# A change to a kernel

A Trainium2 kernel in raw Bass. Each change is traced through the code before it is run; then its result is given, and at the end why.

## The inputs

From the reference program:

~~~python
kernel_name = 'mk_adj_resnorm_d4_adj_64_c667c9'
~~~

The reference program's inputs, by name, type and shape:

~~~text
x: float32 [8, 2048, 64]
adj: float32 [2048, 2048]
L0_gnn_embedding: float32 [2048, 16]
L0_gnn_weight: float32 [16, 3, 64, 64]
L0_gnn_bias: float32 [16, 64]
L1_gnn_a: float32 [128, 1]
L2_gnn_W: float32 [64, 64]
L2_gnn_b: float32 [64]
L3_gnn_intervention_value: float32 [1, 64]
L3_gnn_W1: float32 [64, 128]
L3_gnn_b1: float32 [64]
L3_gnn_W2: float32 [64, 64]
L3_gnn_b2: float32 [64]
~~~

## The kernel

This version passes the check below. Parts that the changes do not touch are left out, as marked.

~~~python
import numpy as np
import concourse.bass as bass
from concourse import mybir
from contextlib import ExitStack
F32 = mybir.dt.float32
F16 = mybir.dt.float16
F8 = mybir.dt.float8e4
I32 = mybir.dt.int32
ALU = mybir.AluOpType
ACT = mybir.ActivationFunctionType
AX = mybir.AxisListType
RED = bass.bass_isa.ReduceOp
# ... lines 13 to 15 left out
N = 2048
NC = 4
# ... lines 18 to 25 left out
cSG, cISG, cKG = 36, 40, 44
# ... lines 27 to 42 left out
def ending(n, s, jj):
    i, b = ENDS[s]
    return 2 * (n % 2) + i, b + jj
def place(p, c, j):
    return 16 * (p - 1) + (4 * c + j if p == 1 else 8 * (c // 2) + PAIR_UNITS.index((c % 2, j)))
# ... lines 48 to 54 left out
def middle_order():
    after = {}
    def at(u, t, *steps):
        after.setdefault((u, t), []).extend(steps)
    for c in range(NC):
        for j in range(4):
            at(4 * c + j + 1, 1, ("sq", 0, c, j))
        u = 4 * c + 4
        at(u, 2, ("var", 0, c))
# ... lines 64 to 69 left out
        for j in range(4):
            at(u + 2, j, ("addrow", c, j))
            at(u + 2, j + 1, ("sq", 1, c, j))
        at(u + 3, 0, ("var", 1, c))
# ... lines 74 to 102 left out
def last_order(after):
# ... lines 104 to 109 left out
    for c in range(NC):
        for j in range(4):
            at(4 * c + j + 3, ("W", c, j))
            at(4 * c + j + 4, ("sq", 2, c, j))
        k = 4 * c + 7
        at(k, ("var", 2, c))
# ... lines 116 to 122 left out
    at(4, ("rows",))
    for it in range(NT):
        at(6 + 2 * it, ("chk", it))
        at(7 + 2 * it, ("sgn", it))
    at(24, ("gmax", 1, 0))
    at(25, ("gcol", 1, 0), ("step", 1, 0))
    at(27, *take(4, 0, "X11", "X12"))
    at(28, cut(4, 0, "X11"), cut(4, 0, "X12"), *take(4, 0, "X21", "X22"))
    at(29, *mixes(4, 0, 1, 3, 2), cut(4, 0, "X22"), cut(4, 0, "S2"), *mixes(4, 0, 4), *take(4, 1, "X11", "X22"))
    at(30, cut(4, 0, "S1"), cut(4, 0, "S3"), cut(4, 0, "S4"), cut(4, 1, "X11"), cut(4, 1, "X22"), *take(4, 1, "X12", "X21"))
    at(31, *mixes(4, 1, 1, 3, 2), cut(4, 1, "X12"), cut(4, 1, "S2"), *mixes(4, 1, 4))
    for i in range(64):
        at(8 + i // 3, ("bt", i))
    for k in range(32):
        order += late.pop(k, []) + (pieces("P", k) + [("E", k)] if k else [])
    half = {}
    def on(h, *steps):
        half.setdefault(h, []).extend(steps)
    for k in sorted(late):
        on(2 * (k - 32), *late[k])
    on(1, cut(4, 1, "S1"))
    on(2, cut(4, 1, "S3"), cut(4, 1, "S4"))
    for n in (5, 6, 7):
        h, (p, g) = 14 * (n - 5), divmod(n - 2, 2)
        on(h, ("gmax", p, g))
        on(h + 2, ("gcol", p, g), ("step", p, g), *take(n, 0, "X11"))
        on(h + 3, *take(n, 0, "X12"), cut(n, 0, "X11"))
        on(h + 4, *take(n, 0, "X21"), cut(n, 0, "X12"))
        on(h + 5, *take(n, 0, "X22"))
        on(h + 6, *mixes(n, 0, 1, 3, 2), cut(n, 0, "X22"))
        on(h + 7, cut(n, 0, "S2"), *mixes(n, 0, 4), *take(n, 1, "X11"))
        on(h + 8, cut(n, 0, "S4"), cut(n, 0, "S1"), *take(n, 1, "X22"))
        on(h + 9, cut(n, 1, "X11"))
        on(h + 10, cut(n, 0, "S3"), *take(n, 1, "X12"))
        on(h + 11, cut(n, 1, "X12"), *take(n, 1, "X21"))
        on(h + 12, *mixes(n, 1, 1, 3, 2), cut(n, 1, "X22"))
        on(h + 13, cut(n, 1, "S2"), *mixes(n, 1, 4))
        on(h + 14, cut(n, 1, "S1"))
        on(h + 15, cut(n, 1, "S3"))
        on(h + 16, cut(n, 1, "S4"))
    on(14, ("flags",))
    on(16, ("total",))
# ... lines 165 to 180 stand in the diff
        if h == 28:
            order.append(("branch",))
        order += half.get(h, [])
        if h < 56:
            n, s, jj = 4 + h // 14, h % 14 // 2, h % 2
            if s == 3:
                order.append(("t22", n, jj))
            order += [("M", n, s, 2 * jj)] + between.get(h, []) + [("M", n, s, 2 * jj + 1), ("V", n, s, jj)]
    return order
def block_of(n, jj, what):
    return 2 * (n % 2) + int(what[1]) - 1, 2 * (int(what[2]) - 1) + jj
def take(n, jj, *whats):
    return [("G", n // 2, *block_of(n, jj, w)) for w in whats]
def mixes(n, jj, *which):
    return [("mix", n, jj, f"S{k}") for k in which]
def cut(n, jj, what):
    return "cut", n, jj, what
MIDDLE, _rest = middle_order()
TAIL = last_order(_rest)
_cut = TAIL.index(("branch",))
BEFORE, AFTER = MIDDLE + TAIL[:_cut], TAIL[_cut + 1:]
def gnn_kernel(nc, x_in, at_in, a_in, embt_in, sm_in, bx_in, w0_in, a12_in, w0bb_in, out):
    ctx = ExitStack()
    with ctx:
        def sb(name, shape, dt):
            return ctx.enter_context(nc.sbuf_tensor(name, shape, dt))
        def sem(name):
            return ctx.enter_context(nc.semaphore(name))
        BW = sb("BW", [128, 65536], F8)
        Bm = BW[:, 0:NT * N].rearrange("p (t n) -> p t n", n=N)
        BT = BW[:, NT * N:].rearrange("p (k t n) -> p k t n", k=4, n=N // 2)
        S = sb("S", [128, 2, NT, BC], F16)
        T = sb("T", [128, NC, 2, N], F16)
        X = sb("X", [128, NT, BC], F32)
        R = sb("R", [128, 3, N], F32)
        WZ = sb("WZ", [128, 2, 3, 1024], F16)
        T3 = sb("T3", [128, 3072], F32)
        SM = sb("SM", [128, 1041], F32)
        hat = sb("hat", [128, 2, 6, 128], F16)
        dg = sb("dg", [128, NT, 128], F16)
        i16 = sb("i16", [128, 128], F16)
        ones = sb("ones", [128, 128], F32)
# ... lines 223 to 228 left out
        cs = sb("cs", [128, 56], F32)
# ... lines 230 to 236 left out
        PS = ctx.enter_context(nc.psum_tensor("PS", [128, 4096], F32))
# ... lines 238 to 264 left out
        s_sq, s_red, s_var, s_sd, s_rs = (sem(f"s_{k}") for k in ("sq", "red", "var", "sd", "rs"))
# ... lines 266 to 269 left out
        s_p = sem("s_p")
# ... lines 271 to 274 left out
        s_gt, s_gh, s_gl, s_gm, s_gmx, s_gmc, s_gmr, s_kg = (
# ... lines 276 to 285 left out
        def bank(b):
            return PS[:, b * 512:(b + 1) * 512]
        def col(k):
            return cs[:, k:k + 1]
# ... lines 290 to 298 left out
        def block(j):
            return slice(512 * j, 512 * j + 512)
# ... lines 301 to 311 left out
        half = [flatR[:, 1024 * k:1024 * k + 1024] for k in range(6)]
# ... lines 313 to 323 left out
        ST = T3[:, 2560:2944].rearrange("p (a k n) -> p a k n", a=4, k=3)
# ... lines 325 to 332 left out
        RAW = T[:, 2:4, :, :].rearrange("p c h n -> p (c h n)").bitcast(F32)
        NB = [T[:, 2 + h, 0, 1024:2048].bitcast(F32) for h in range(2)]
# ... lines 335 to 346 left out
        def mask(what, jj):
            i = int(what[1])
            if what[0] == "T":
                return BT[:, i - 1, :, block(jj)]
            return Bm[:, 8 * (i - 1):8 * i, block(2 * (int(what[2]) - 1) + jj)]
        def slot_done(n, s, jj):
            return 32 + 14 * (n - 4) + 2 * s + jj + 1
# ... lines 354 to 361 left out
        def numbers(*kinds):
            return {x: n for n, x in enumerate(y for y in TAIL if y[0] in kinds)}
        GN = {x[1:]: n for x, n in numbers("G").items()}
        MN = numbers("mix")
        CN = {x: n for n, x in enumerate(y for y in TAIL if y[0] == "cut" or y[:2] == ("G", 1))}
        CPN = {x: n for n, x in enumerate(y for y in TAIL if y[0] == "t22" or y[0] == "V" and y[2] in (0, 2))}
        ADN = {x: n for n, x in enumerate(y for y in TAIL if y[0] == "V" and y[2] in (1, 3, 4, 5))}
# ... lines 369 to 372 left out
        def take_rt():
            held = {}
            for x in TAIL:
# ... lines 376 to 378 left out
                elif x[0] == "t22" or x[0] == "V":
# ... lines 380 to 382 left out
                    if s in ENDS:
                        held[buf] = place(x[1] // 2, *ending(x[1], s, jj)) + 1
# ... lines 385 to 387 left out
        def pair_bank(n, s, jj):
            return (2 if s in (1, 3, 5) else 4 if n % 2 == 0 else 0) + jj
# ... lines 390 to 406 left out
        def take_banks():
            held = {1: (s_u1, 12), 2: (s_u1, 11), 3: (s_wmc, 1), 4: (s_nb, 1), 5: (s_nb, 2), 6: (s_wnc, 1), 7: (s_wnc, 2)}
            for steps, banks in ((HEAD, (3, 4, 5, 6, 7)), (MIDDLE, (1,)), (TAIL, (3, 4, 5, 6, 7))):
# ... lines 410 to 416 left out
                for step in steps:
                    kind = step[0]
                    if kind == "M":
                        m, s, q = step[1:]
                        if s == 0 and q == 0:
                            banks = (6, 7, *((0, 1) if m % 2 == 0 else (4, 5)))
                            for k in range(30, 32) if m == 4 else ():
                                held[product_bank(k)] = (s_gt, k - 15)
                            if m == 4:
                                held[2] = (s_gt, 14)
                        elif s == 4 and q == 2:
                            banks = (6, 7)
                        if q % 2 == 0:
                            x = pair_bank(m, s, q // 2)
# ... lines 431 to 439 left out
                    elif kind == "F":
                        done = (s_y3, order3(*step[1:]) + 1)
                    elif kind == "G":
                        done = (s_ut, GN[step[1:]] + 1)
                    elif kind == "gcol":
                        done = (s_gmr, 2 * (step[1] - 1) + step[2] + 1)
                    elif kind == "total":
                        done = (s_tot, 2)
                    elif kind == "t22":
                        done = (s_cp, CPN[step] + 1)
                    else:
                        continue
                    b = banks[n % len(banks)]
                    n += 1
                    aux_bank[step] = b
                    aux_free[step] = held[b]
                    held[b] = done
        def order3(c, j):
            return place(3, c, j) - 32
        def after_slot(n, s, jj):
            if s in (0, 2):
                return s_cp, CPN["V", n, s, jj] + 1
            if s == 6:
                return s_gt, 16 + 2 * (n - 4) + jj + 1
            return s_ad, ADN["V", n, s, jj] + 1
        def product_bank(k):
            return k % 3
        take_banks()
        def product_free(k):
            if k < 3:
                return (unit_free["P", 0], last_of_1, (s_za, 3 * (last_round(2) + 1)))[k]
            return (s_zl, k - 2) if k < 19 else (s_gt, k - 18)
        last_of_1 = [({"dx": s_dx, "t1": s_t1e, "mean": s_msum}[x[0]], x[1] + 1)
                     for x in MIDDLE if aux_bank.get(x) == 1][-1]
        SQN, SQPREV, VARN, RSN = {}, {}, {}, {}
        def norm_key(x):
            return (3, *x[1:3]) if x[0][-1] == "3" else x[1:]
        def number_norms():
            held = {}
            for x in MIDDLE + TAIL:
                if x[0] == "sq":
                    buf = 0 if x[1] < 2 else 2 * x[1] - 3 + len([y for y in SQN if y[0] == x[1]]) % 2
# ... lines 482 to 500 stand in the diff
            if L == 3:
                return ST[:, 2 + order3(c, j) // 2 % 2, k, 8 * (j % 2):8 * (j % 2) + 8 * m]
            return ST[:, (c % 2) + (2 if L == 1 else 0), k, :]
        def sync_head(e):
            def tiles_of_x(k):
                t = XGROUPS[k]
                e.dma_start(X[:, t, :], xr[:, t, :]).then_inc(s_x[k], 16)
            def pair(m):
                if m >= 3:
                    e.wait_ge(s_bm, 2 * m - 4)
                h, t = divmod(2 * m, NT)
                e.dma_start(flatR[:, 2048 * (m % 3):2048 * (m % 3) + 2048].rearrange("p (t i) -> p t i", t=2),
                            atr[:, h, t:t + 2, :]).then_inc(s_ring[m % 3], 16)
            tiles_of_x(0)
            e.dma_start(half[0], atr[:, 0, 0, :]).then_inc(s_half, 16)
            e.dma_start(half[1], atr[:, 0, 1, :]).then_inc(s_ring[0], 16)
            tiles_of_x(1)
            e.dma_start(w0, w0_in).then_inc(s_w0, 16)
            tiles_of_x(2)
            pair(1)
            tiles_of_x(3)
            pair(2)
            pair(3)
            e.dma_start(SM[:, :], sm_in).then_inc(s_small, 16)
            e.dma_start(BX, bx_in.rearrange("p (k n) -> p k n", n=128)).then_inc(s_bx, 16)
            tiles_of_x(4)
            pair(4)
            pair(5)
            for h in range(2):
                e.dma_start(T3[64 * h:64 * h + D, 0:1024 + C], embt_in[D * h:D * h + D, :]).then_inc(s_embed, 16)
            tiles_of_x(5)
            for m in range(6, NT):
                pair(m)
            e.wait_ge(s_zp, 8 * NT)
            for it in range(NT):
                if it:
                    e.wait_ge(s_sign, it)
                e.dma_start(rowt, ar[it]).then_inc(s_land, 16)
        def sync_fast(e):
            for u, (c, j) in enumerate(x[1:] for x in TAIL if x[0] == "out"):
                e.wait_ge(s_n[3], u + 1)
                e.dma_start(orr[:, c, 4 * j:4 * j + 4, :], xpart(c, j)).then_inc(s_out, 16)
# ... lines 543 to 552 left out
        def by_weight(e, o, c, j, kind):
            for k in range(4):
                t = 4 * j + k
                ok = o[:, 128 * k:128 * k + 128]
                th, tl = T[:, c, 0, 128 * t:128 * t + 128], T[:, c, 1, 128 * t:128 * t + 128]
# ... lines 558 to 561 left out
        def beside(e, o, c, j, kd, alone=False, on=False):
            e.matmul(o, hat[:, 0, kd, :], T[:, c, 0, block(j)], start=alone, stop=False, skip_group_check=on)
            e.matmul(o, hat[:, 0, kd, :], T[:, c, 1, block(j)], start=False, stop=False, skip_group_check=on)
            return e.matmul(o, hat[:, 1, kd, :], T[:, c, 0, block(j)], start=False, stop=True, skip_group_check=on)
        def quarter(e, o, c, j, q, last=True):
            for t in range(4 * q, 4 * q + 4):
                for h in range(2):
                    m = e.matmul(o, stile(h, t, c), Bm[:, t, block(j)], start=(t == 0 and h == 0),
# ... lines 570 to 593 left out
        def pe_t1(e, step):
# ... lines 595 to 598 left out
            for k in range(4):
                t = 4 * j + k
                e.matmul(o[:, 128 * k:128 * k + 128], T[:, c, 0, 128 * t:128 * t + 128], i16[:, :], start=True, stop=False)
                m = e.matmul(o[:, 128 * k:128 * k + 128], T[:, c, 1, 128 * t:128 * t + 128], i16[:, :], start=False, stop=True)
            m.then_inc(s_t1m, 1)
        def tensor_head(e):
            for jt in range(NT):
                e.wait_ge(s_bm, jt + 1)
                e.wait_ge(s_xhi, jt + 1)
                if jt < NT - 1:
                    for h in range(2):
                        if h:
                            e.wait_ge(s_xlo, jt + 1)
                        for c in range(NC):
                            for j in range(2):
                                e.matmul(bank(2 * c + j), stile(h, jt, c), Bm[:, jt, block(j)],
                                         start=(jt == 0 and h == 0), stop=False)
                else:
                    e.wait_ge(s_xlo, jt + 1)
                    for c in range(NC):
                        for j in range(2):
                            e.matmul(bank(2 * c + j), stile(0, jt, c), Bm[:, jt, block(j)], start=False, stop=False)
                            e.matmul(bank(2 * c + j), stile(1, jt, c), Bm[:, jt, block(j)], start=False,
# ... lines 622 to 655 left out
        def tensor_steps(e, steps):
            for step in steps:
# ... lines 658 to 666 left out
                elif kind == "Z":
# ... lines 668 to 674 left out
                    halves = ([DX[:, c % 2, h, k0] for h in range(2)], [T[:, c, h, k0] for h in range(2)],
                              [U2[:, u % 3, h, 128 * t:128 * t + 128] for h in range(2)])
                    for g in range(2):
# ... lines 678 to 684 left out
                        for i in range(9):
                            kd, part = divmod(i, 3)
                            zh, wh = ((0, 0), (0, 1), (1, 0))[part]
                            for q in range(2):
                                r = slice(64 * q, 64 * q + 64)
                                m = e.matmul(bank(b0 + q), halves[kd][zh][r, :], WZ[r, wh, kd, block(g)],
# ... lines 691 to 696 left out
                elif kind == "P":
# ... lines 698 to 718 left out
                    m.then_inc(s_p, 1)
                elif kind == "M":
# ... lines 721 to 723 left out
                    o, b = bank(pair_bank(n, s, jj)), mask(by, jj)
# ... lines 725 to 736 left out
                    if q % 2 == 1:
                        if last:
                            m = beside(e, o, *ending(n, s, jj), 1, on=s > 1)
                        m.then_inc(s_p, 1)
                elif kind == "t22":
                    n, jj = step[1:]
                    beside(e, pe_aux(e, step), *ending(n, 4, jj), 1, True).then_inc(s_t2, 1)
# ... lines 744 to 758 left out
                elif kind == "G":
# ... lines 760 to 764 left out
                    else:
                        e.wait_ge(s_gl, place(p - 1, c, j) + 1)
# ... lines 767 to 773 left out
                elif kind == "F":
                    c, j = step[1:]
                    o = pe_aux(e, step)
                    e.wait_ge(s_gl, place(3, c, j) + 1)
# ... lines 778 to 814 left out
        def act_e1(e, n):
# ... lines 816 to 822 left out
            e.activation(T[:, c, 0, block(j)], bank(b), ACT.Copy, scale=1.0 / EDGE).then_inc(s_u1h, 1)
# ... lines 824 to 828 left out
        def act_dx(e, u):
# ... lines 830 to 835 left out
            e.activation(DX[:, c % 2, 0, block(j)], bank(aux_bank["dx", u]), ACT.Copy,
# ... lines 837 to 842 left out
        def scalar_steps(e, steps):
            def fn(o, i, f, **kw):
                return e.activation(o, i, f, **kw)
            for step in steps:
# ... lines 847 to 849 left out
                elif kind == "dx":
                    act_dx(e, step[1])
                elif kind == "t1":
                    act_t1(e, step[1])
                elif kind == "E2":
                    act_e2(e, step[1])
                elif kind == "scales" and step[1] == 0:
                    e.wait_ge(s_xc, NT)
                    e.wait_ge(s_hs, 2)
                    for t in range(2):
                        fn(hat[:, 0, t:4:2, :], BD[:, t::2, :], ACT.Copy,
                           scale=cs[:, cRho64 + t:cRho64 + t + 1]).then_inc(s_hh, 1)
                elif kind == "Z":
                    u, t = step[1:]
                    c, j = divmod(u, 4)
                    n4, it = 4 * u + t, 4 * j + t
                    if n4:
                        e.wait_ge(s_ab, n4)
                    for g in range(2):
                        e.wait_ge(s_acc[0], 5 * n4 + (3, 5)[g])
                        e.wait_ge(s_acc[1], 5 * n4 + (2, 5)[g])
                        ps = zpair(2 * n4 + g)
                        for d in range(DV, 8):
                            fn(grid(AT[:, 3 * g + d - DV, :]), ps[:, :, d, :], ACT.Copy,
                               scale=emb[:, it, 8 * g + d:8 * g + d + 1]).then_inc(s_za, 1)
                elif kind == "sq":
                    L, c, j = step[1:]
                    u = 4 * c + j
                    if L == 0:
                        e.wait_ge(s_add, 4 * u + 4)
                    else:
                        e.wait_ge((None, s_y1, s_y2, s_y3)[L], (order3(c, j) if L == 3 else u) + 1)
                    if L == 3 and summed_by_act(c, j):
                        r = order3(c, j) // 2
                        if r >= 2:
                            e.wait_ge(s_rs, RSN[first_of(*ORDER3[2 * r - 4])] + 1)
                            e.wait_ge(s_sq, SQN[L, c, j])
                        o, q = four(sq_buf(L, c, j)), st_part(L, c, j, 0)
                        for i in range(8):
                            t, d = i // 2, slice(64 * (i % 2), 64 * (i % 2) + 64)
                            m = fn(o[:, t, d], X[:, 4 * j + t, 128 * c + d.start:128 * c + d.stop], ACT.Square, accum_out=q[:, i:i + 1])
                        m.then_inc(s_sq, 1)
# ... lines 892 to 903 stand in the diff
                    e.wait_ge(s_neg, step[1] + 1)
                    fn(ROW[:, 1, :], ROW[:, 1, :], ACT.Exp).then_inc(s_exp, 1)
                elif kind == "split":
                    c, j = step[1:]
                    e.wait_ge(s_p2, 4 * c + 4)
                    e.wait_ge(s_n[1], 4 * c + j + 1)
                    fn(spart(0, c, j), xpart(c, j), ACT.Copy).then_inc(s_sh, 1)
                elif kind == "E":
                    k = step[1]
                    p, u = divmod(k, 16)
                    c, j = divmod(u, 4)
                    e.wait_ge(s_p, k + 1)
                    if p == 0:
                        fn(T[:, c, 0, block(j)], bank(product_bank(k)), ACT.Copy, scale=1.0 / EDGE).then_inc(s_zh, 1)
                    else:
                        if RTW[step] is not None:
                            e.wait_ge(s_gl, RTW[step])
                        e.wait_ge(s_sc, 1)
                        fn(RT[k % 4], bank(product_bank(k)), ACT.Relu, scale=col(cKG0)).then_inc(s_gt, 1)
                elif kind == "V" and step[2] in (0, 2, 6):
                    n, s, jj = step[1:]
                    p, g = divmod(n, 2)
                    e.wait_ge(s_p, slot_done(n, s, jj))
                    e.wait_ge(s_gl, RTW[step])
                    e.wait_ge(s_kg, 2 * (p - 2) + g + 1)
                    o, i = RT[rt_buf(s, jj)], bank(pair_bank(n, s, jj))
                    if s == 6:
                        fn(o, i, ACT.Relu, scale=col(cKG + g)).then_inc(s_gt, 1)
                    else:
                        fn(o, i, ACT.Copy, scale=col(cKG + g)).then_inc(s_cp, 1)
                elif kind == "t22":
                    n, jj = step[1:]
                    e.wait_ge(s_t2, 2 * (n - 4) + jj + 1)
                    e.wait_ge(s_gl, RTW[step])
                    fn(RT[rt_buf(3, jj)], bank(aux_bank[step]), ACT.Copy, scale=col(cKG + n % 2)).then_inc(s_cp, 1)
                elif kind == "cut":
                    n, jj, what = step[1:]
                    if what[0] == "X":
                        e.wait_ge(s_ut, GN[(n // 2, *block_of(n, jj, what))] + 1)
                    else:
                        e.wait_ge(s_mx, MN["mix", n, jj, what] + 1)
                    if what in ("S1", "S2", "S3"):
                        if n > 4:
                            e.wait_ge(s_p, slot_done(n - 1, {"S2": 2, "S1": 3, "S3": 4}[what], 1))
                    elif n >= 6:
                        e.wait_ge(s_p, slot_done(n - 2, [x[0] for x in SLOTS].index(what), 1))
                    else:
                        e.wait_ge(s_p, 16 + 4 * block_of(n, jj, "X21" if what == "S4" else what)[0] + 4)
                    fn(half_of(n, what, 0, jj), four(MADE[what]), ACT.Copy).then_inc(s_uh, 1)
                elif kind == "v0":
                    c, j = step[1:]
                    e.wait_ge(s_p, 4 * c + 4)
# ... lines 956 to 963 left out
                elif kind == "D":
                    c, j = step[1:]
                    e.wait_ge(s_d, 4 * c + j + 1)
                    fn(T[:, c, 0, block(j)], bank(aux_bank[step]), ACT.Copy, scale=1.0 / EDGE).then_inc(s_dh, 1)
# ... lines 968 to 985 left out
        def ts(e, o, i, s1, s2, o1, o2=None):
            if o2 is None:
                return e.tensor_scalar(o, i, s1, None, o1)
            return e.tensor_scalar(o, i, s1, s2, o1, o2)
# ... lines 990 to 997 left out
        def scaled(e, c, j):
            v = xpart(c, j).rearrange("p t (b o) -> p t b o", o=C)
            r = st_part(3, c, j, 2).rearrange("p (t b) -> p t b", b=2).unsqueeze(3).broadcast_to([128, 4, 2, C])
            return e.tensor_tensor(v, v, r, ALU.mult)
        def dve_dx(e, u):
            c, j = divmod(u, 4)
            e.wait_ge(s_dxh, u + 1)
            lo_half(e, DX[:, c % 2, 1, block(j)], bank(aux_bank["dx", u]), DX[:, c % 2, 0, block(j)], s_dx)
# ... lines 1006 to 1016 left out
        def dve_e1(e, n):
# ... lines 1018 to 1020 left out
            lo_half(e, T[:, c, 1, block(j)], bank(b), T[:, c, 0, block(j)], s_u1)
# ... lines 1022 to 1026 left out
        def vector_head(e):
# ... lines 1028 to 1078 left out
            for jt in range(NT):
# ... lines 1080 to 1083 left out
                edges(e, Bm[:, jt, 0:1024], half[jt % 6]).then_inc(s_bm, 1)
# ... lines 1085 to 1087 left out
            for step in HEAD:
                kind = step[0]
                if kind == "R":
                    n = NT + step[1]
                    e.wait_ge(s_ring[n // 2 % 3], 16 * (n // 6 + 1))
                    edges(e, Bm[:, step[1], 1024:2048], half[n % 6]).then_inc(s_bm, 1)
# ... lines 1094 to 1111 left out
                elif kind == "wn":
                    e.wait_ge(s_wn, 1)
                    red(e, cs[:, cNM:cNM + 4], bank(6).rearrange("p (k n) -> p k n", n=128), ALU.max).then_inc(s_wnc, 1)
                    e.wait_ge(s_wn, 2)
                    red(e, cs[:, cW2:cW2 + 2], bank(7)[:, 0:256].rearrange("p (k n) -> p k n", n=128),
                        ALU.max).then_inc(s_wnc, 1)
                    e.wait_ge(s_wnc, 2)
                    vc(ts(e, cs[:, cW2:cW2 + 2], cs[:, cW2:cW2 + 2], 1e-30, 1.0 / 16384, ALU.max, ALU.mult))
                    vc(ts(e, col(cFin), col(cW2), LAM, None, ALU.mult))
                    e.reciprocal(cs[:, cW2:cW2 + 2], cs[:, cW2:cW2 + 2]).then_inc(s_hs, 1)
# ... lines 1122 to 1140 left out
        def vector_steps(e, steps, fc):
            def pair(k):
                return cs[:, k:k + 2]
            def scales_b(qmax):
# ... lines 1145 to 1151 left out
                fc(e.tensor_tensor(col(cHB), cs[:, cNG:cNG + 1], cs[:, cNM:cNM + 1], ALU.add))
# ... lines 1153 to 1158 left out
                fc(ts(e, cs[:, cSG:cSG + 4], ones[:, 0:4], col(cT2), None, ALU.mult))
                fc(ts(e, cs[:, cISG:cISG + 4], ones[:, 0:4], col(cHB), None, ALU.mult))
                fc(e.tensor_copy(col(cFirst), col(cT1)))
            def high(f, c, j, n, largest):
                hi = T[:, c, 0, block(j)]
                ts(e, hi, f, 0.0, None, ALU.max).then_inc(s_gh, 1)
                if largest:
                    e.wait_ge(s_gh, n + 1)
                    red(e, gm[:, c, j:j + 1], hi, ALU.max).then_inc(s_gm, 1)
            def scales_c():
# ... lines 1169 to 1174 left out
                for t in range(2):
                    e.wait_ge(s_hh, 2 + t)
                    stt(e, hat[:, 1, t:4:2, :], BD[:, t::2, :], cs[:, cRho64 + t:cRho64 + t + 1], hat[:, 0, t:4:2, :],
                        ALU.mult, ALU.subtract).then_inc(s_hl, 1)
            for step in steps:
# ... lines 1180 to 1205 left out
                    fc(ts(e, pair(cRho), pair(cNM), 1e-30, 1.0 / 400, ALU.max, ALU.mult))
                    fc(e.reciprocal(pair(cRho), pair(cRho)))
                    fc(ts(e, pair(cRho), pair(cRho), 1.0, None, ALU.min))
                    fc(e.tensor_tensor(pair(cRho), pair(cRho), pair(cRho64), ALU.min))
                    ts(e, pair(cRho64), pair(cRho), EDGE, None, ALU.mult).then_inc(s_hs, 1)
                elif kind == "Z":
                    u, t = step[1:]
                    c, j = divmod(u, 4)
                    n4, it = 4 * u + t, 4 * j + t
                    xv, yv = grid(X[:, it, chunk(c)]), grid(Y[n4 % 3])
                    if c == 0:
                        e.wait_ge(s_xc, it + 1)
                    for g in range(2):
                        e.wait_ge(s_zp, 2 * n4 + g + 1)
                        ps = zpair(2 * n4 + g)
                        for d in range(DV):
                            k, i = (5 * g + d) % 2, (5 * g + d) // 2
                            w = emb[:, it, 8 * g + d:8 * g + d + 1]
                            if i:
                                e.wait_ge(s_acc[k], 5 * n4 + i)
                            if k == 1 and i == 0:
                                if n4 >= 3:
                                    e.wait_ge(s_add, n4 - 2)
                                m = ts(e, yv, ps[:, :, d, :], w, None, ALU.mult)
                            else:
                                v = (xv, yv)[k]
                                m = stt(e, v, ps[:, :, d, :], w, v, ALU.mult, ALU.add)
                            m.then_inc(s_acc[k], 1)
                elif kind == "sq":
                    L, c, j = step[1:]
                    if L == 3 and summed_by_act(c, j):
                        continue
                    o = st_part(L, c, j, 0)
                    e.wait_ge(s_sq, SQN[L, c, j] + 1)
                    red(e, o if L == 3 else o[:, 8 * j:8 * j + 8], grid(sq_buf(L, c, j)), ALU.add).then_inc(s_red, 1)
                elif kind == "var":
                    L, c = step[1:]
                    e.wait_ge(s_red, REDN[L, c, 3] + 1)
                    if L < 2 and c >= 2:
                        e.wait_ge(s_n[L], 4 * (c - 1))
                    elif L == 2:
                        e.wait_ge(*((s_n[0], 12 + 4 * c) if c < 2 else (s_n[2], 4 * (c - 1))))
# ... lines 1248 to 1265 stand in the diff
                    fc(ts(e, s0, s0, -0.5, 1.5, ALU.mult, ALU.add))
                    e.tensor_tensor(s2, s1, s0, ALU.mult).then_inc(s_rs, 1)
                elif kind == "apply":
                    L, c, j = step[1:]
                    e.wait_ge(s_rs, RSN[L, c] + 1)
                    v = xpart(c, j).rearrange("p t (b o) -> p t b o", o=C)
                    r = st_part(L, c, j, 2)[:, 8 * j:8 * j + 8].rearrange("p (t b) -> p t b", b=2)
                    e.tensor_tensor(v, v, r.unsqueeze(3).broadcast_to([128, 4, 2, C]), ALU.mult).then_inc(s_n[L], 1)
                elif kind == "row_a":
                    c = step[1]
                    e.wait_ge(s_mean, c + 1)
                    if c:
                        e.wait_ge(s_y1, 4 * c)
                    red(e, ROW[:, 0, :], bank(aux_bank["mean", c]).rearrange("p (t d) -> p d t", d=128),
                        ALU.add).then_inc(s_msum, 1)
                    e.wait_ge(s_msum, c + 1)
                    ts(e, ROW[:, 1, :], ROW[:, 0, :], 1 / LAM / N, 0.0, ALU.mult, ALU.min).then_inc(s_neg, 1)
                    fc(ts(e, ROW[:, 0, :], ROW[:, 0, :], 1 / LAM / N, 0.0, ALU.mult, ALU.max))
                elif kind == "row_b":
                    c = step[1]
                    row = grid(ROW[:, 0, :])
                    e.wait_ge(s_exp, c + 1)
                    fc(stt(e, ROW[:, 0, :], ROW[:, 1, :], -1.0, ROW[:, 0, :], ALU.add, ALU.add))
                    fc(red(e, wst[:, :], row, ALU.add))
                    fc(ts(e, wst[:, :], wst[:, :], -1.0 / C, None, ALU.mult))
                    fc(e.tensor_tensor(row, row, wst[:, :].unsqueeze(2).broadcast_to([128, 2, C]), ALU.add))
                    ts(e, ROW[:, 0, :], ROW[:, 0, :], LAM, None, ALU.mult).then_inc(s_row, 1)
                elif kind == "E":
                    k = step[1]
                    p, u = divmod(k, 16)
                    c, j = divmod(u, 4)
                    hi = T[:, c, 0, block(j)]
                    if p == 0:
                        e.wait_ge(s_zh, k + 1)
                        lo_half(e, T[:, c, 1, block(j)], bank(product_bank(k)), hi, s_zl)
                    else:
                        e.wait_ge(s_gt, k - 15)
                        high(RT[k % 4], c, j, k - 16, True)
                elif kind == "V" and step[2] not in (0, 2):
# ... lines 1305 to 1311 stand in the diff
                        if s == 4:
                            e.wait_ge(s_ad, ADN["V", n, 3, jj] + 1)
                        else:
                            e.wait_ge(s_cp, CPN[("t22", n, jj) if s == 3 else ("V", n, 0 if s == 1 else 2, jj)] + 1)
                        stt(e, f, bank(pair_bank(n, s, jj)), cs[:, cKG + g:cKG + g + 1], f, ALU.mult, ALU.add).then_inc(s_ad, 1)
                        if s == 3:
# ... lines 1318 to 1328 stand in the diff
                    def made(w):
                        e.wait_ge(s_ut, GN[(n // 2, *block_of(n, jj, w))] + 1)
                    a, b = {"S1": ("X21", "X22"), "S2": ("S1", "X11"), "S3": ("X11", "X21"), "S4": ("X12", "S2")}[what]
                    for w in (a, b):
                        if w[0] == "X":
                            made(w)
                        else:
                            e.wait_ge(s_mx, MN["mix", n, jj, w] + 1)
                    if what == "S3":
                        e.wait_ge(s_mx, MN["mix", n, jj, "S1"] + 1)
                    elif what == "S4":
                        e.wait_ge(s_ul, CN["cut", n, jj, "X12"] + 1)
                    else:
                        e.wait_ge(s_ul, cut_before(n, jj, what))
                    e.tensor_tensor(MADE[what], MADE[a], MADE[b], ALU.add if what == "S1" else ALU.subtract).then_inc(s_mx, 1)
                elif kind == "W":
                    c, j = step[1:]
                    ps = bank(aux_bank[step])
                    e.wait_ge(s_w, 4 * c + j + 1)
                    e.wait_ge(s_bl, 4 * c + j + 1)
                    e.wait_ge(s_sc, 1)
                    for i in range(4):
                        t = 4 * j + i
                        v = X[:, t, chunk(c)]
                        m = stt(e, v, ps[:, 128 * i:128 * i + 128], cw[:, t:t + 1], v, ALU.mult, ALU.add)
                    m.then_inc(s_y2, 1)
                elif kind == "v0t":
                    c = step[1]
                    e.wait_ge(s_n[2], 4 * c + 1)
                    if c:
                        e.wait_ge(s_vh, 4 * c - 3)
                        e.wait_ge(s_vl, 4 * c - 3)
                    stt(e, V0T, X[:, 0, chunk(c)], col(cRest), ROWI, ALU.mult, ALU.add).then_inc(s_vt, 1)
                elif kind == "v0":
                    c, j = step[1:]
                    e.wait_ge(s_vh, 4 * c + j + 1)
                    if j == 0:
                        stt(e, stile(1, 0, c), V0T, col(cSV), stile(0, 0, c), ALU.mult, ALU.subtract)
                        stt(e, S[:, 1, 1:4, chunk(c)], X[:, 1:4, chunk(c)], col(cSV), S[:, 0, 1:4, chunk(c)],
                            ALU.mult, ALU.subtract).then_inc(s_vl, 1)
                    else:
                        stt(e, spart(1, c, j), xpart(c, j), col(cSV), spart(0, c, j), ALU.mult, ALU.subtract).then_inc(s_vl, 1)
                elif kind == "D":
                    c, j = step[1:]
                    e.wait_ge(s_dh, 4 * c + j + 1)
                    lo_half(e, T[:, c, 1, block(j)], bank(aux_bank[step]), T[:, c, 0, block(j)], s_dl)
# ... lines 1375 to 1396 left out
                elif kind == "step":
                    p, g = step[1:]
                    sG, iG = cs[:, cSG + g:cSG + g + 1], cs[:, cISG + g:cISG + g + 1]
# ... lines 1400 to 1411 left out
                    fc(ts(e, cs[:, cKG + g:cKG + g + 1], sG, iG, col(cIRho + 1), ALU.mult, ALU.mult))
# ... lines 1413 to 1419 left out
                elif kind == "fin":
                    g = step[1]
                    fc(ts(e, rk[:, g, :], rmax, cs[:, cISG + g:cISG + g + 1], col(cFin), ALU.mult, ALU.mult))
                elif kind == "F":
                    c, j = step[1:]
                    ps = bank(aux_bank[step])
                    e.wait_ge(s_f, order3(c, j) + 1)
# ... lines 1427 to 1432 left out
                elif kind == "out" and not by_gpsimd(*step[1:]):
                    c, j = step[1:]
                    e.wait_ge(s_rs, RSN[first_of(c, j)] + 1)
                    e.wait_ge(s_n[3], order3(c, j))
# ... lines 1437 to 1452 left out
                elif kind == "verdict":
# ... lines 1454 to 1456 left out
                    f = lambda k: cs[:, cF + k:cF + k + 1]
# ... lines 1458 to 1461 left out
                    ts(e, cs[:, cF - 2:cF], sums[:, 1, :], 0.0, None, ALU.not_equal)
# ... lines 1463 to 1468 left out
                    red(e, fi[:, :], cs[:, cF - 2:cF + 6], ALU.max).then_inc(s_flag, 1)
# ... lines 1470 to 1502 left out
        def gpsimd_steps(e, steps, pc):
            def add(o, a, b, f=ALU.add):
                return e.tensor_tensor(o, a, b, f)
            for step in steps:
# ... lines 1507 to 1511 left out
                elif kind == "bt":
# ... lines 1513 to 1516 left out
                    d = {f"T{i}": BT[:, i - 1, t, cols] for i in (1, 2, 3, 4)}
# ... lines 1518 to 1579 left out
                elif kind == "E" and step[1] >= 16:
                    k = step[1]
                    c, j = divmod(k - 16, 4)
                    e.wait_ge(s_gh, k - 15)
                    add(T[:, c, 1, block(j)], RT[k % 4], T[:, c, 0, block(j)], ALU.subtract).then_inc(s_gl, 1)
                elif kind == "V" and step[1] < 7 and step[2] == 6:
                    n, s, jj = step[1:]
                    k = place(n // 2, *ending(n, s, jj))
                    c, j = ending(n, s, jj)
                    e.wait_ge(s_gh, k + 1)
                    e.wait_ge(s_gl, k)
                    add(T[:, c, 1, block(j)], RT[rt_buf(s, jj)], T[:, c, 0, block(j)], ALU.subtract).then_inc(s_gl, 1)
                elif kind == "out" and by_gpsimd(*step[1:]):
                    c, j = step[1:]
                    e.wait_ge(s_rs, RSN[first_of(c, j)] + 1)
                    e.wait_ge(s_n[3], order3(c, j))
# ... lines 1596 to 1598 left out
        E = T[:, :, :, :].rearrange("p c h n -> p (c h n)").bitcast(F32).rearrange("p (t n) -> p t n", t=NT)
# ... lines 1600 to 1613 left out
        def slow_entry(e):
            e.wait_ge(s_p, slot_done(5, 6, 1))
            e.wait_ge(s_gt, 16 + 4)
# ... lines 1617 to 1622 left out
        def sync_slow(e):
# ... lines 1624 to 1649 left out
            for k, src in enumerate((sm_in[:, 512:640], sm_in[:, 768:896], bx_in[:, 0:128], bx_in[:, 128:256])):
# ... lines 1651 to 1661 left out
        def tensor_slow(e):
# ... lines 1663 to 1681 left out
            def linear(b, kinds):
                for k in range(4):
                    for n, kind in enumerate(kinds):
# ... lines 1685 to 1689 left out
            for it in range(NT):
                after_vector()
                for k, src in enumerate((X, V, E)):
# ... lines 1693 to 1755 left out
        def vector_slow(e):
# ... lines 1757 to 1779 left out
            def norm(it):
                xt = grid(X[:, it, :])
                s0, s1, s2 = (ST[:, 0, k, 0:8] for k in range(3))
                wide = lambda s: s.unsqueeze(2).broadcast_to([128, B, C])
                vc(red(e, s0, xt, ALU.add))
                vc(ts(e, s0, s0, -1.0 / C, None, ALU.mult))
                vc(e.tensor_tensor(xt, xt, wide(s0), ALU.add))
                vc(e.tensor_tensor(grid(tmp), xt, xt, ALU.mult))
                vc(red(e, s0, grid(tmp), ALU.add))
                vc(ts(e, s2, s0, 1.0 / C, 1e-5, ALU.mult, ALU.add))
                ask(q_da, "act")
                vc(e.reciprocal(s1, s1))
                vc(e.tensor_tensor(s0, s1, s1, ALU.mult))
                vc(e.tensor_tensor(s0, s0, s2, ALU.mult))
                vc(ts(e, s0, s0, -0.5, 1.5, ALU.mult, ALU.add))
                vc(e.tensor_tensor(s1, s1, s0, ALU.mult))
                vc(e.tensor_tensor(xt, xt, wide(s1), ALU.mult))
# ... lines 1797 to 1934 left out
def kernel(**inputs):
# ... lines 1936 to 1939 left out
    def blocks(w):
        z = np.zeros_like(w)
        return np.block([[w, z], [z, w]])
    x, adj = arr("x"), arr("adj")
    emb, w0, w0b = arr("L0_gnn_embedding"), arr("L0_gnn_weight"), arr("L0_gnn_bias")
    w1t, w2 = arr("L3_gnn_W1").T, arr("L3_gnn_W2")
    rows = np.stack([arr("L2_gnn_b"), arr("L3_gnn_b2"), arr("L3_gnn_intervention_value")[0], arr("L3_gnn_b1")])
    empty = np.zeros((128, 128), np.float32)
    host = {
        "x_in": x.transpose(1, 0, 2).reshape(16, 128, 512).transpose(1, 0, 2).reshape(128, 8192),
        "at_in": adj.T.reshape(16, 128, 2, 1024).transpose(1, 2, 0, 3).reshape(128, 32768),
        "a_in": adj,
        "embt_in": np.concatenate([np.concatenate([emb.T[:, 1024 * h:1024 * h + 1024], w0b], 1) for h in range(2)]),
        "sm_in": np.concatenate([np.tile(rows.reshape(1, 256), (128, 1)),
                                 emb.reshape(16, 128, 16).transpose(1, 0, 2).reshape(128, 256),
                                 blocks(w1t[0:64]), empty, blocks(w1t[64:128]), empty,
                                 np.diagonal(adj).reshape(16, 128).T,
                                 np.tile(arr("L3_gnn_b2").reshape(64, 1), (2, 1))], 1),
        "bx_in": np.concatenate([blocks(w2.T), blocks(arr("L2_gnn_W").T), blocks(w2)], 1),
# ... lines 1959 to 1967 left out
        args.append(nc.dram_tensor(name, a.shape, mybir.dt.from_np(a.dtype), kind="ExternalInput").ap())
# ... lines 1969 to 1973 left out
~~~

## The check

Each version is built for the chip and then run in the instruction-level simulator with its race detector on. The run must end, and the outputs must be finite and agree with the reference within bounds. A version can fail by a data race, a semaphore race, a deadlock, NaN or inf, wrong values, a read of memory that it has not written, or a refusal by the build. The simulator fills memory that was never written with NaN and refuses most reads of bytes that still belong to an earlier tile.

## Change 1, to the kernel above

~~~diff
--- before.py
+++ after.py
@@ -165,16 +165,19 @@
     on(17, ("verdict",))
     between = {}
     for n, s, jj, h in ((6, 1, 0, 33), (6, 1, 1, 34), (6, 4, 0, 41), (6, 4, 1, 42), (6, 5, 0, 43), (6, 5, 1, 44), (6, 6, 0, 44),
-                        (6, 6, 1, 45), (7, 1, 0, 47), (7, 1, 1, 48), (7, 4, 0, 52), (7, 4, 1, 53), (7, 5, 0, 54), (7, 5, 1, 55)):
+                        (6, 6, 1, 45), (7, 1, 0, 47), (7, 1, 1, 48), (7, 4, 0, 52), (7, 4, 1, 53)):
         on(h, ("F", *ending(n, s, jj)), ("sq", 3, *ending(n, s, jj)))
-    for n, s, h in ((6, 1, 36), (6, 4, 43), (6, 5, 46), (6, 6, 47), (7, 1, 49), (7, 4, 54), (7, 5, 56)):
+    def outs(n, s):
+        return [("out", *ending(n, s, jj)) for jj in range(2)]
+    for n, s, h in ((6, 1, 36), (6, 4, 43), (6, 5, 46), (6, 6, 47), (7, 1, 49)):
         u = ending(n, s, 0)
-        on(h, ("var3", *u, 2), ("rs3", *u, 2), ("out", *u), ("out", *ending(n, s, 1)))
-    u, v = ending(7, 6, 0), ending(7, 6, 1)
-    between[55] = [("F", *u)]
-    w = half[56]
-    half[56] = [("sq", 3, *u), *w[:2], ("F", *v), ("sq", 3, *v), ("var3", *u, 1), ("rs3", *u, 1), *w[2:], ("out", *u),
-                ("var3", *v, 1), ("rs3", *v, 1), ("out", *v)]
+        on(h, ("var3", *u), ("root3", *u), ("rs3", *u), *outs(n, s))
+    r, (u, v), (x, y) = ending(7, 4, 0), [ending(7, 5, jj) for jj in range(2)], [ending(7, 6, jj) for jj in range(2)]
+    on(54, ("var3", *r), ("root3", *r), ("F", *u), ("sq", 3, *u), ("rs3", *r), *outs(7, 4))
+    on(55, ("F", *v))
+    between[55] = [("F", *x), ("sq", 3, *v), ("var3", *u)]
+    on(56, ("root3", *u), ("rs3", *u), *outs(7, 5), ("F", *y), ("sq", 3, *x), ("sq", 3, *y), ("var3", *x), ("root3", *x),
+       ("rs3", *x), *outs(7, 6))
     for g in range(2):
         on((29, 44)[g], ("fin", g))
     for h in range(57):
@@ -482,19 +485,19 @@
                     SQPREV[x[1:]] = held.get(buf)
                     SQN[x[1:]] = len(SQN)
                     held[buf] = x[1:]
-                elif x[0] in ("var", "var3"):
+                elif x[0] in ("var", "root3"):
                     VARN[norm_key(x)] = len(VARN)
                 elif x[0] in ("rs", "rs3"):
                     RSN[norm_key(x)] = len(RSN)
         number_norms()
-        REDN = {x: n for n, x in enumerate(y for y in SQN if y[0] < 3 or not order3(*y[1:]) < 14)}
+        REDN = {x: n for n, x in enumerate(y for y in SQN if y[0] < 3 or order3(*y[1:]) > 12)}
         ORDER3 = [ending(n, s, jj) for n in (6, 7) for s in ENDS for jj in range(2)]
         def first_of(c, j):
             return (3, c, j) if (3, c, j) in VARN else (3, c, j - 1)
         def by_gpsimd(c, j):
-            return order3(c, j) < 8 or order3(c, j) in (12, 13)
+            return order3(c, j) < 8 or 10 <= order3(c, j) < 14
         def summed_by_act(c, j):
-            return order3(c, j) < 14
+            return order3(c, j) < 13
         def sq_buf(L, c, j):
             return SQ[0] if L < 2 else SQC[2 * L - 4 + [y for y in SQN if y[0] == L].index((L, c, j)) % 2]
         def st_part(L, c, j, k, m=1):
@@ -892,12 +895,14 @@
                         continue
                     if L == 3:
                         e.wait_ge(s_sq, SQN[L, c, j])
+                        if order3(c, j) == 15:
+                            e.wait_ge(s_red, REDN[(3, *ORDER3[13])] + 1)
                     elif SQPREV[L, c, j] is not None:
                         e.wait_ge(s_red, REDN[SQPREV[L, c, j]] + 1)
                     fn(four(sq_buf(L, c, j)), xpart(c, j), ACT.Square).then_inc(s_sq, 1)
-                elif kind in ("var", "var3"):
+                elif kind in ("var", "root3"):
                     L, c, j = (*norm_key(step), 0)[:3]
-                    m = step[3] if L == 3 else 1
+                    m = 2 if L == 3 else 1
                     e.wait_ge(s_var, VARN[norm_key(step)] + 1)
                     fn(st_part(L, c, j, 1, m), st_part(L, c, j, 2, m), ACT.Sqrt).then_inc(s_sd, 1)
                 elif kind == "row_a":
@@ -1248,18 +1253,19 @@
                     a, b = ((1 / 64 / 4096, 1e-5 / 4096), (1 / 64 / 4096, 1e-5), (1 / 64 / 4096, 1e-5))[L]
                     ts(e, st_part(L, c, 0, 2), st_part(L, c, 0, 0), a, b, ALU.mult, ALU.add).then_inc(s_var, 1)
                 elif kind == "var3":
-                    c, j, m = step[1:]
-                    if summed_by_act(c, j):
-                        e.wait_ge(s_sq, SQN[3, c, j + m - 1] + 1)
-                    else:
-                        e.wait_ge(s_red, REDN[3, c, j] + 1)
+                    c, j = step[1:]
+                    for i in (j, j + 1):
+                        if summed_by_act(c, i):
+                            e.wait_ge(s_sq, SQN[3, c, i] + 1)
+                        else:
+                            e.wait_ge(s_red, REDN[3, c, i] + 1)
                     r = order3(c, j) // 2
                     e.wait_ge(*((s_n[1], 16) if r < 2 else (s_n[3], 2 * r - 2)))
-                    ts(e, st_part(3, c, j, 2, m), st_part(3, c, j, 0, m), 1 / 64, 1e-5 * 4096, ALU.mult, ALU.add).then_inc(s_var, 1)
+                    ts(e, st_part(3, c, j, 2, 2), st_part(3, c, j, 0, 2), 1 / 64, 1e-5 * 4096, ALU.mult, ALU.add).then_inc(s_var, 1)
                 elif kind in ("rs", "rs3"):
                     L, c, j = (*norm_key(step), 0)[:3]
                     e.wait_ge(s_sd, VARN[norm_key(step)] + 1)
-                    s0, s1, s2 = (st_part(L, c, j, k, step[3] if L == 3 else 1) for k in range(3))
+                    s0, s1, s2 = (st_part(L, c, j, k, 2 if L == 3 else 1) for k in range(3))
                     fc(e.reciprocal(s1, s1))
                     fc(e.tensor_tensor(s0, s1, s1, ALU.mult))
                     fc(e.tensor_tensor(s0, s0, s2, ALU.mult))
@@ -1305,7 +1311,9 @@
                     n, s, jj = step[1:]
                     p, g = divmod(n, 2)
                     f = RT[rt_buf(s, jj)]
-                    if s == 6:
+                    if s == 6 and n == 7:
+                        e.wait_ge(s_p, slot_done(n, s, jj))
+                    elif s == 6:
                         e.wait_ge(s_gt, 16 + 2 * (n - 4) + jj + 1)
                     else:
                         e.wait_ge(s_p, slot_done(n, s, jj))
@@ -1318,11 +1326,17 @@
                             continue
                         e.wait_ge(s_ad, ADN[step] + 1)
                     c, j = ending(n, s, jj)
-                    high(f, c, j, place(p, c, j), p == 2)
+                    if n == 7 and s == 6:
+                        ts(e, T[:, c, 0, block(j)], bank(pair_bank(n, s, jj)), cs[:, cKG + g:cKG + g + 1], 0.0, ALU.mult,
+                           ALU.max).then_inc(s_gh, 1)
+                    else:
+                        high(f, c, j, place(p, c, j), p == 2)
                     e.wait_ge(s_gh, place(p, c, j) + 1)
                     if s == 6 and n < 7:
                         continue
                     e.wait_ge(s_gl, place(p, c, j))
+                    if s == 6:
+                        e.wait_ge(s_gt, 16 + 2 * (n - 4) + jj + 1)
                     stt(e, T[:, c, 1, block(j)], f, 0.0, T[:, c, 0, block(j)], ALU.max, ALU.subtract).then_inc(s_gl, 1)
                 elif kind == "mix":
                     n, jj, what = step[1:]
~~~

### Trace

1. The diff, hunk by hunk.
   - Schedule: `F`/`sq` of (7,5) leave the list. `var3` splits into `var3` and `root3`. The steps at h 54, 55, `between[55]` and 56 are rebuilt.
   - `number_norms`: `VARN` counts `root3`; `REDN` takes layer-3 units with `order3` > 12; `by_gpsimd` covers 10 to 13; `summed_by_act` stops below 13.
   - Scalar `sq`: an extra `s_red` wait for order 15. Scalar root: kind renamed, m fixed at 2.
   - Vector `var3`: a wait per unit, width 2. `rs3`: width 2.
   - Vector `V`, s = 6, n = 7: the wait on `s_gt` becomes a wait on `s_p`; a `ts` reads `bank(pair_bank(n, s, jj))` and writes `T[:, c, 0, block(j)]`; `s_gt` is waited on later, before the `stt`.

2. Numbers for the schedule. `order3` follows `ORDER3`: n = 6 gives 0 to 7; (7,1) is 8, 9; (7,4) is 10, 11; (7,5) is 12, 13; (7,6) is 14, 15. `ENDS` and `PAIR_UNITS` are left out, but `ORDER3` runs `for s in ENDS` and the schedule names s = 1, 4, 5, 6. At h = 54 the slot is (7,6,0), at h = 55 it is (7,6,1). `V` of (7,5,0) ends h = 52, of (7,5,1) ends h = 53.

3. Does any rebuilt order deadlock? Vector runs: `var3 r`, `F u`, `rs3 r`, V(7,6,0), `F v`, `F x`, `sq v`, `var3 u`, V(7,6,1), `rs3 u`, `F y`, `sq x`, `sq y`, `var3 x`, `rs3 x`, `out` 14 and 15. Scalar runs: `root3 r`, `sq u`, V(7,6,0), `sq v`, V(7,6,1), `root3 u`, `sq x`, `sq y`, `root3 x`. TensorE runs `F u`, the M pair of h = 54, `F v`, M, `F x`, M, `F y`. `F x` needs `s_gl` from V(7,6,0), which precedes Vector's `F x`. Scalar's `sq v` needs `s_y3` ≥ 14 from `F v`, earlier on Vector than `sq v`. V(7,6,0) on Vector needs `s_gt` ≥ 16+6+1 = 23 from Scalar, which before it needs only `s_y3` ≥ 13 from `F u`. No cycle appears.

4. Do the counters agree with the new order? `var3` and `root3` both run r, u, x, so `s_var` counts match `VARN`, and `rs3` keeps the same order. `sq` order is 10, 11, 12, 13, 14, 15, so `SQN` rises by unit. `REDN` gives 13, 14 and 15 the last three numbers, and these are the units whose vector `sq` is not skipped by `summed_by_act`. The steps agree on both sides.

5. Is a square buffer overwritten while read? `sq_buf` alternates by index: 12 and 14 use `SQC[2]`, 13 and 15 use `SQC[3]`. Unit 12 is written only by Scalar with `accum_out`, and unit 14 waits `s_sq` for it. Unit 13 is read by Vector's `red`; unit 15 writes after `e.wait_ge(s_red, REDN[(3, *ORDER3[13])] + 1)`. That line closes it.

6. Statistics. Pair r uses `ST` slot 2 + r % 2. Pair 6 (12, 13) reuses the slot of pair 4. Scalar's accumulation for 12 waits `RSN[first_of(*ORDER3[8])] + 1`. `var3 u` overwrites part 2, which outs 8 and 9 read, after `s_n[3]` ≥ 10; `var3 x` waits for 12. `var3 u` waits `s_sq` for 12 and `s_red` for 13. `st_part(..., 2)` spans 16 columns from the even j, covering both units.

7. Outputs. GpSimd now also takes 10 and 11, with operands in X and ST, both SBUF. Each out waits `s_n[3]` ≥ its own order: 10 after 9 (Vector), 14 on Vector after 13 (GpSimd). The chain is total.

8. Now V at (7,6,jj). Vector:
   `if s == 6 and n == 7: e.wait_ge(s_p, slot_done(n, s, jj))`, then
   `ts(e, T[:, c, 0, block(j)], bank(pair_bank(n, s, jj)), ...)`.
   Scalar, unchanged: `e.wait_ge(s_p, slot_done(n, s, jj))`, `e.wait_ge(s_gl, RTW[step])`, `e.wait_ge(s_kg, ...)`, then `fn(o, i, ACT.Relu, scale=col(cKG + g))` with `i = bank(pair_bank(n, s, jj))`.
   For jj = 0, `slot_done` is 32 + 42 + 12 + 0 + 1 = 87; for jj = 1 it is 88. `pair_bank(7, 6, jj)` is 0 + jj, since s = 6 is not in (1, 3, 5) and n is odd. Both engines read bank 0 (then bank 1), all 128 partitions, 512 columns, released by the same `s_p` value.

9. Does something order the two reads? Before the change Vector waited `s_gt`, which Scalar raises on finishing its read, and Vector took `f` from SBUF. Now that wait stands after the `ts`, guarding only the `stt` that reads `f`. The other direction would need Scalar to wait for `s_gh` of this unit; its branch has no `s_gh` wait. `s_gl` through `RTW[step]` could only serve if it named a count reached after this `ts`; `take_rt` records `place(...) + 1` of an earlier holder of the buffer, and the unit's own `s_gl` increment follows a wait on Scalar's `s_gt`, so such a count would deadlock. `s_kg` comes from the `step` long before. Nothing orders them.

10. Is a read against a read a conflict? The Trainium skill's PSUM page says that any two of TensorE, ScalarE and VectorE touching one bank and quadrant at once raise `PSUM_COLLISION`, ScalarE read with VectorE read included, and colliding readers mostly get wrong data. The kernel elsewhere pays for this: Scalar's `Z` waits `s_acc[0]` and `s_acc[1]` until Vector has finished its reads of that pair, although Scalar writes only its own `AT`; `E` with p = 0 lets Vector read the bank after `s_zh`. So the new overlap lacks the separation that the other shared banks have.

11. Other effects of the hunk. The `ts` has one PSUM input, an fp16 SBUF output and a pointer scalar from `cs`, which the PSUM page allows. `f` is read by the `stt` after `s_gt` ≥ 23 or 24. Bank reuse after s = 6 is released by `s_gt` alone, but the aux banks of late n = 7 are 6 and 7, so the fast path does not rewrite banks 0 and 1. The slow path's lines are partly left out.

12. Weighing. Schedule, counters, square buffers and statistics close. The fault left is the pair of unordered reads of banks 0 and 1 by Scalar and Vector, both triggered by the same `s_p` count. The absence of order holds on every schedule, so the race detector is expected to report a PSUM bank conflict at V(7,6,0), before any output comparison. The remaining doubt is whether the detector counts read against read.

Verdict before the run: it fails with a data race (chance of passing: 14 in 100).

### Result

The version failed with a data race.

~~~text
PsumBankConflict: PSUM bank conflict (core 0): Activation READ(PS) and the earlier DVE READ(PS) both use PSUM bank 0, partitions 0-31, and nothing orders them: the earlier instruction is DVE instruction #1712 and engine Activation is only synchronized with DVE instructions through #1706.
Prior Instruction I-34357 : DVE TensorScalarPtr wait:S[s_p]>=87 out=[dt.float16@T_set+12288:[[16384, 128], [1, 512]]] in=[dt.float32@PS_set:[[4096, 128], [1, 512]], dt.float32@cs_set+45:[[56, 128], [1, 1]], 0] op0=AluOpType.mult reverse0=False op1=AluOpType.max reverse1=False apply_transpose=False is_tensor_scalar_addr=False is_scalar_tensor_tensor=False is_tensor_tensor_scan=False negate_second_output=False  update:S[s_gh]++1
Current Instruction I-37026 : ACT Activation wait:S[s_kg]>=4 out=[dt.float32@R_set:[[6144, 128], [1, 512]]] in=[dt.float32@PS_set:[[4096, 128], [1, 512]], 0, dt.float32@cs_set+45:[[56, 128], [1, 1]], 0] func=ActivationFunctionType.Relu  update:S[s_gt]++1
~~~

## Trying a fix

Steps 8 and 9 found it: at `s_p` 87, DVE #1712 and Activation I-37026 both read bank 0, while Activation is synchronized only through #1706. The repair must order the reads. Waiting in Scalar's branch for this unit's `s_gh` keeps Vector's early direct read, for bank 1 too.

~~~diff
--- before.py
+++ after.py
@@ -934,4 +934,6 @@
                     o, i = RT[rt_buf(s, jj)], bank(pair_bank(n, s, jj))
                     if s == 6:
+                        if n == 7:
+                            e.wait_ge(s_gh, place(p, *ending(n, s, jj)) + 1)
                         fn(o, i, ACT.Relu, scale=col(cKG + g)).then_inc(s_gt, 1)
                     else:
~~~

The `ts` raises `s_gh` to 47 or 48 when its read has finished, so Scalar's read of bank 0 or 1 follows it. The `ts` itself waits for no later Scalar step: `root3 r` and `sq v` precede the matching Scalar branches, and `s_gt` guards only the `stt`. No cycle results and no count changes. The remaining risk is a second fault in the rebuilt tail of squares and statistics, which the stop at bank 0 could hide. Chance of passing: 88 in 100.

The patched version passed the check.

The run confirms that Vector's read before Scalar's removes the conflict and that no second fault shows; the patched version was not run on a chip. The wait cures the fault and adds no more order than needed. It gives up the overlap of Scalar's Relu with Vector's `ts`, and keeps the early direct read. The 47 and 48 rest on the left-out `ENDS` and `PAIR_UNITS`, so they are likely only. The printed lines show no second place to mend.

## Why change 1 failed

The rule comes from the Trainium skill's PSUM page: ScalarE and VectorE reading one bank and quadrant together raise `PSUM_COLLISION`, and colliding readers mostly get wrong data. Before the change `e.wait_ge(s_gt, 16 + 2 * (n - 4) + jj + 1)` stood before `high`, and `f` came from SBUF, so Vector never read that bank there. A chip would be at risk whenever the two reads overlap, which the shared trigger makes likely (not run).

The trace in hindsight. Steps 8 to 10 decided it. Recounted: `slot_done` 87 and 88, banks 0 and 1, and `s_gt` 23 and 24 match the code. One detail is false: step 3 says that Scalar needs only `s_y3` ≥ 13 before V(7,6,0), but `root3 r` also waits on `s_var`, and `sq u` on `s_rs` and `s_sq`. Those counts come from earlier steps, so its finding of no cycle stands, and the patched version ran to its end with one more wait in Scalar's branch. Step 9 excluded `RTW` though most of `take_rt` is left out; the message confirms that nothing ordered the reads. Steps 2, 5 and 6 rest on the left-out `ENDS`, and step 11's bank reuse partly on left-out lines. The failing run settles step 12's doubt: the detector counts two reads.

To carry over. When a change moves a read from an SBUF copy to the PSUM bank itself, check that the engine making the copy is ordered with the new reader, because reads by ScalarE and VectorE of the same bank and quadrant at the same time also collide.
